# A change to a kernel

A Trainium2 kernel in Tile for eight cores. Each change is traced through the code before it is run; then its result is given, and at the end why.

## The inputs

From the reference program:

~~~python
kernel_name = 'mk_xattn_seq_d1_seqx_r4_c5e457'
~~~

The reference program's inputs, by name, type and shape, before any split over the cores:

~~~text
x: bfloat16 [4, 512, 512]
ctx_2048: bfloat16 [4, 64, 512]
mask_Bx1xSxS2_ff0: bfloat16 [4, 1, 512, 64]
L0_xattn_Wq: bfloat16 [512, 512]
L0_xattn_bq: bfloat16 [512]
L0_xattn_Wk: bfloat16 [512, 128]
L0_xattn_bk: bfloat16 [128]
L0_xattn_Wv: bfloat16 [512, 128]
L0_xattn_bv: bfloat16 [128]
L0_xattn_Wo: bfloat16 [512, 512]
L0_xattn_bo: bfloat16 [512]
L0_xattn_gamma: bfloat16 [512]
L0_xattn_beta: bfloat16 [512]
~~~

## The kernel

This version passes the check below.

~~~python
from concourse import bass, mybir
from concourse.libnrt import ArmIdentity, get_dma_mask_from_physical
BF16 = mybir.dt.bfloat16
F32 = mybir.dt.float32
ALU = mybir.AluOpType
ACT = mybir.ActivationFunctionType
AX = mybir.AxisListType
ET = mybir.EngineType
N_ARMS = 256
P = 128
H = 512
NK = 4
NC = 4
S = 64
R = 2
HD = 16
G = 4
EPS = 1e-6
PW = 34
ORDER = """
bkbq warm cT@0 bvdma sel kid0 warm2 xT0@1 cTe xTe0 xT1@0 kid1 gm kn@2 xTe1 kne cTd mT@3 mTe bq@1 bqe
kps@4 kse0 kse1 Q0_0@2 qo0_0_0 qo0_0_1 va kd0_0 kd1_0 Q1_0@1 qo1_0_1 kd0_1 kd1_1 Q0_1@4 row0_0 kd0_2
kd1_2 V@2 row1_0 ve0 qo0_1_0 S1@3 qo1_0_0 K1@0 row1_1 qo0_1_1 S0@5 row0_1 mx1 Q1_1@6 nb1 qo1_1_1
S5@1 qo1_1_0 S2@3 S3@4 S4@7 mx0 ve1 mx2 N1 K0@2 nb0 mx3 N0 S7@3 K2@6 nb2 N2 ex1 PV1@4 ex0 PV0@4 nw1
mx4 nb3 K3@7 N3 K4@2 mx7 nb4 N4 ex2 ex3 xb0 nr1 mx5 nb7 ex4 K7@4 N7 ex7 PV2@7 PV3@7 nr3 S6@1 nx1
K5@6 nb5 AT0_01@2 ae0_01 PV4@3 nx3 N5 YI0@7 PV7@4 mx6 nr7 AT0_23@2 Y0_01 ex5 xb1 nx7 PV5@3 nr5
ae0_23 nb6 nw5 nx5 Y0_23 bn0 K6@2 N6 ex6 ag0 ln0 YI1@3 AT1_3@6 tt0 AT1_01@6 PV6@4 ae1_01 ae1_3 Y1_01
nr6 nx6 AT1_2@6 Y1_3 le0 out0 ae1_2 Y1_2 bn1 ag1 ln1 le1 tt1 out1
"""
def input_shard_spec():
    ab = ("core_a", "core_b")
    return {
        "x": (ab, "hbm", None),
        "ctx_2048": (ab, None, None),
        "mask_Bx1xSxS2_ff0": (ab, None, "hbm", None),
    }
def _rank0_of(arm):
    base = int(arm) - int(arm) % 8
    for k in range(base, base + 8):
        other = ArmIdentity(k, n=N_ARMS)
        if other.logical % 8 == 0:
            return other
    raise AssertionError
def _mask(src, dst):
    return get_dma_mask_from_physical(int(src) % 128, int(dst) % 128)
def _links(src, dst):
    return (src.pa.pnc // 2) ^ (dst.pa.pnc // 2)
def kernel(tc, ins, outs):
    nc = tc.nc
    out = outs[0].rearrange("b (h r p) d -> (b h) r p d", h=2, r=R, p=P)
    x = ins["x"][0].rearrange("(r p) d -> p r d", p=P)
    ctx = ins["ctx_2048"][0]
    mask = ins["mask_Bx1xSxS2_ff0"][0, 0].rearrange("(r p) s -> p r s", p=P)
    Wq = ins["L0_xattn_Wq"].rearrange("(p k) n -> p k n", k=NK)
    Wk = ins["L0_xattn_Wk"].rearrange("(p k) n -> p k n", k=NK)
    Wv = ins["L0_xattn_Wv"].rearrange("(p k) n -> p k n", k=NK)
    Wo = ins["L0_xattn_Wo"].rearrange("(k p) n -> p k n", k=NK)
    PE, DVE, ACTE, POOL, SP = ET.PE, ET.DVE, ET.Activation, ET.Pool, ET.SP
    lo, hi = slice(0, S), slice(S, P)
    with (
        tc.sbuf_pool(name="sb", bufs=1) as sb,
        tc.psum_pool(name="ps", bufs=1) as ps,
    ):
        def tile(name, shape, dtype=BF16):
            return sb.tile([P] + list(shape), dtype, name=name)
        ctx_sb = sb.tile([S, H], BF16, name="ctx_sb")
        x_sb = tile("x_sb", [R, H])
        m_sb = tile("m_sb", [R, S])
        wk_sb = tile("wk_sb", [NK, P])
        wv_sb = tile("wv_sb", [NK, P])
        wq_sb = [tile(f"wq{i}", [NK, 256]) for i in range(2)]
        wo_sb = tile("wo_sb", [NK, H])
        brow = tile("brow", [H + 2 * P])
        bo_b = tile("bo_b", [H])
        xb = tile("xb", [R, H])
        gam = tile("gam", [H])
        bet = tile("bet", [H])
        ident = tile("ident", [P])
        ones = tile("ones", [P])
        zero = tile("zero", [P])
        gm = tile("gm", [G], F32)
        gmi = tile("gmi", [P], F32)
        gmb = tile("gmb", [G, S])
        eps = tile("eps", [1], F32)
        sel = tile("sel", [8, G, HD])
        bk_r = brow[:, 0:P]
        bq_r = brow[:, P:P + H]
        bv_r = brow[:, P + H:2 * P + H]
        QM = [tile(f"QM{i}", [NC, R, P]) for i in range(2)]
        KM = [tile(f"KM{i}", [NC, G, S]) for i in range(2)]
        VA = tile("VA", [8, PW])
        cT = tile("cT", [NK, 2, S])
        kn = tile("kn", [S])
        k_sb = tile("k_sb", [NC, S])
        mT = tile("mT", [R, P])
        xT = tile("xT", [NK, R, P])
        bq = tile("bq", [NC], F32)
        y_sb = [tile(f"y{r}", [H]) for r in range(R)]
        an = [tile(f"an{r}", [H]) for r in range(R)]
        aT = [tile(f"aT{r}", [NK, P]) for r in range(R)]
        rec = [tile(f"rec{r}", [NC, 8], F32) for r in range(R)]
        gath = [tile(f"gath{r}", [7, H]) for r in range(R)]
        def row(name):
            return ins[name][:].unsqueeze(0)
        turn = {}
        def bank(name, b, dtype=F32, n=512):
            turn[name] = ps.tile([P, n], dtype, tag=f"b{b}", bufs=1, name=name)
            return turn[name]
        def mm(*args, **kw):
            nc.tensor.matmul(*args, **kw)
        def warm(n):
            for _ in range(n):
                mm(turn["wu"][:], zero[:], zero[:, 0:1].to_broadcast([P, 512]), start=True, stop=True)
        def c_transpose(b):
            t = bank("cT", b, BF16, 1024)
            for k in range(NK):
                nc.tensor.transpose(t[:, k * S:(k + 1) * S], ctx_sb[:, k::NK], ident[0:S, 0:S])
        def c_out():
            nc.vector.tensor_copy(cT[:, :, 0, :], turn["cT"][:, 0:NK * S].rearrange("p (k s) -> p k s", k=NK))
        def c_twice():
            nc.gpsimd.tensor_copy(cT[:, :, 1, :], cT[:, :, 0, :])
        def x_transpose(b, r):
            t = bank(f"xT{r}", b, BF16, 1024)
            for k in range(NK):
                nc.tensor.transpose(t[:, k * P:(k + 1) * P], x_sb[:, r, k::NK], ident[:])
        def x_out(r):
            nc.scalar.copy(xT[:, :, r, :], turn[f"xT{r}"][:, 0:H].rearrange("p (k n) -> p k n", k=NK))
        def kn_mm(b):
            o = bank("kn", b)[:, 0:S]
            for k in range(NK):
                mm(o, wk_sb[:, k, :], cT[:, k, 0, :], start=(k == 0), stop=False)
            mm(o, bk_r, ones[:, 0:S], start=False, stop=True)
        def kn_out():
            nc.vector.tensor_copy(kn[:], turn["kn"][:, 0:S])
        def k_mm(b):
            o = bank("kps", b)
            for c in range(NC):
                mm(
                    o[:, c * S:(c + 1) * S], sel[:, 2 * c:2 * c + 2].rearrange("p a g d -> p (a g d)"), kn[:],
                    start=True, stop=True,
                )
        def k_out(c0, c1):
            nc.vector.tensor_copy(
                k_sb[:, c0:c1].rearrange("p c s -> p (c s)"), turn["kps"][:, c0 * S:c1 * S])
        def k_ident(i):
            h = (hi, lo)[i]
            nc.vector.tensor_copy(
                KM[i][h].rearrange("p c g s -> p (c g) s"), ident[h, h].unsqueeze(1).to_broadcast([S, NC * G, S]))
        def k_diag(i, c0, n):
            h = (lo, hi)[i]
            nc.vector.tensor_tensor(
                KM[i][h, c0:c0 + n], k_sb[h, c0:c0 + n].unsqueeze(2).to_broadcast([S, n, G, S]),
                gmb[h].unsqueeze(1).to_broadcast([S, n, G, S]), op=ALU.mult,
            )
        def group_mask():
            nc.vector.tensor_copy(gmi[:], ident[:])
            nc.vector.tensor_reduce(
                gm[:], gmi[:].rearrange("p (h g d) -> p g h d", h=2, g=G), axis=AX.XY, op=ALU.max,
            )
            nc.vector.tensor_scalar(
                gmb[:], gm[:].unsqueeze(2).to_broadcast([P, G, S]), 0.25, None, op0=ALU.mult,
            )
        def m_transpose(b):
            t = bank("mT", b, BF16, 1024)
            for r in range(R):
                for h in (lo, hi):
                    nc.tensor.transpose(t[h, r * P:(r + 1) * P], m_sb[:, r], ident[:])
        def m_out():
            nc.scalar.copy(mT[:].rearrange("p r n -> p (r n)"), turn["mT"][:, 0:R * P])
        def mask_rows(eng, i, r):
            h = (hi, lo)[i]
            eng.tensor_copy(QM[i][h, :, r, :], mT[h, r].unsqueeze(1).to_broadcast([S, NC, P]))
        def bq_mm(b):
            o = bank("bq", b)
            for c in range(NC):
                mm(o[:, c:c + 1], bq_r[:, c * P:(c + 1) * P], ones[:, 0:1], start=True, stop=True)
        def bq_out():
            nc.scalar.copy(bq[:], turn["bq"][:, 0:NC])
        def q_mm(b, r, p):
            t = bank(f"q{r}_{p}", b)
            for c in (2 * p, 2 * p + 1):
                o = t[:, (c % 2) * P:(c % 2 + 1) * P]
                for k in range(NK):
                    mm(
                        o, wq_sb[p][:, k, (c % 2) * P:(c % 2 + 1) * P], xT[:, k, r, :],
                        start=(k == 0), stop=(r == 1 and k == NK - 1),
                    )
                if r == 0:
                    mm(o, bq_r[:, c * P:(c + 1) * P], ones[:], start=False, stop=True)
        def q_out(r, p, i):
            h = (lo, hi)[i]
            t = turn[f"q{r}_{p}"]
            if r == 0:
                nc.scalar.copy(QM[i][h, 2 * p:2 * p + 2, 0, :], t[h, 0:2 * P].rearrange("p (c n) -> p c n", c=2))
            else:
                for c in (2 * p, 2 * p + 1):
                    nc.scalar.activation(
                        QM[i][h, c, 1, :], t[h, (c % 2) * P:(c % 2 + 1) * P], ACT.Identity, bias=bq[h, c:c + 1])
        def v_mm(b):
            o = bank("v", b)[:, 0:P]
            for k in range(NK):
                mm(o, cT[:, k].rearrange("p a s -> p (a s)"), wv_sb[:, k, :], start=(k == 0), stop=False)
            mm(o, ones[:], bv_r, start=False, stop=True)
        def v_out(i):
            h = (lo, hi)[i]
            nc.vector.tensor_copy(
                VA[h, :, i * HD:(i + 1) * HD], turn["v"][h, 0:P].rearrange("p (k d) -> p k d", d=HD))
        nm, nmb, pT = {}, {}, {}
        def s_mm(b, n):
            r, c = divmod(n, NC)
            t = bank(f"s{n}", b)
            for i in range(2):
                mm(
                    t[:, i * 256:(i + 1) * 256], QM[i][:, c, r, :],
                    KM[i][:, c].rearrange("p g s -> p (g s)"), start=True, stop=True,
                )
        def s_max(n):
            nm[n] = sb.tile([P, 8], BF16, name=f"nm{n}")
            nc.vector.tensor_reduce(
                nm[n][:], turn[f"s{n}"][:].rearrange("p (h s) -> p h s", s=S), axis=AX.X, op=ALU.max, negate=True)
        def spread(n):
            nmb[n] = sb.tile([P, 8, S], BF16, name=f"nmb{n}")
            nc.gpsimd.tensor_copy(nmb[n][:], nm[n][:].unsqueeze(2).to_broadcast([P, 8, S]))
        def t_qk(b, n):
            r, c = divmod(n, NC)
            t = bank(f"t{n}", b)
            for j in range(4):
                i, pr = j // 2, j % 2
                mm(
                    t[:, j * P:(j + 1) * P],
                    KM[i][:, c, 2 * pr:2 * pr + 2].rearrange("p g s -> p (g s)"), QM[i][:, c, r, :],
                    start=(j == 0), stop=False,
                )
        def t_max(n):
            for j in range(4):
                mm(
                    turn[f"t{n}"][:, j * P:(j + 1) * P], nmb[n][:, 2 * j:2 * j + 2].rearrange("p h s -> p (h s)"),
                    ident[:], start=False, stop=(j == 3),
                )
        def t_exp(n):
            pT[n] = sb.tile([P, 4, P], BF16, name=f"pT{n}")
            nc.scalar.activation(pT[n][:].rearrange("p j n -> p (j n)"), turn[f"t{n}"][:], ACT.Exp)
        def pv_mm(b, n):
            r, c = divmod(n, NC)
            name = f"pv{n // 2}"
            if name not in turn:
                bank(name, b)
            for j in range(4):
                at = ((c % 2) * 4 + j) * PW
                mm(turn[name][:, at:at + PW], pT[n][:, j, :], VA[:, 2 * c + j // 2, :], start=True, stop=True)
        def heads(n, w):
            r, c = divmod(n, NC)
            c0 = c + 1 - w
            at = (c0 % 2) * 4 * PW
            v = turn[f"pv{n // 2}"][:, at:at + 4 * w * PW].rearrange("p (j w) -> p j w", w=PW)
            rc = rec[r][:, c0:c0 + w].rearrange("p c h -> p (c h)").rearrange("p (j h) -> p j h", h=2)
            o = an[r][:, c0 * P:(c0 + w) * P].rearrange("p (j h d) -> p j h d", j=4 * w, h=2)
            return v[:, :, 0:32].rearrange("p j (h d) -> p j h d", h=2), v[:, :, 32:34], rc, o
        wide = {}
        def inverse(n, w):
            _, sums, rc, _ = heads(n, w)
            nc.vector.reciprocal(rc, sums)
        def pv_out(n):
            wide[n] = sb.tile([P, 8, 2, HD], F32, name=f"w{n}")
            nc.scalar.copy(wide[n][:], heads(n, 2)[0])
        def norm(n, w):
            v, _, rc, o = heads(n, w)
            eng = nc.vector
            if n in wide:
                v, eng = wide[n][:], nc.gpsimd
            eng.tensor_tensor(o, v, rc.unsqueeze(3).to_broadcast([P, 4 * w, 2, HD]), op=ALU.mult)
        def x_bias(r):
            nc.vector.tensor_tensor(xb[:, r], x_sb[:, r], bo_b[:], op=ALU.add)
        def y_init(b, r):
            mm(bank(f"y{r}", b)[:], ident[:], xb[:, r, :], start=True, stop=False)
        def a_transpose(b, r, ks):
            name = f"a{r}"
            if name not in turn:
                bank(name, b, BF16, 1024)
            for k in ks:
                nc.tensor.transpose(turn[name][:, k * P:(k + 1) * P], an[r][:, k * P:(k + 1) * P], ident[:])
        def a_out(eng, r, ks):
            k0, k1 = ks[0], ks[-1] + 1
            eng(aT[r][:, k0:k1].rearrange("p k n -> p (k n)"), turn[f"a{r}"][:, k0 * P:k1 * P])
        left = {r: NK for r in range(R)}
        def y_mm(r, ks):
            for k in ks:
                left[r] -= 1
                mm(turn[f"y{r}"][:], aT[r][:, k, :], wo_sb[:, k, :], start=False, stop=(left[r] == 0))
        st = [sb.tile([P, 6], F32, name=f"st{r}") for r in range(R)]
        mv = [sb.tile([P, 2], F32, name=f"mv{r}") for r in range(R)]
        rs = [sb.tile([P, 1], F32, name=f"rs{r}") for r in range(R)]
        tt = [sb.tile([P, H], F32, name=f"tt{r}") for r in range(R)]
        def ln_ln(r):
            nc.scalar.activation(rs[r][:], mv[r][:, 1:2], ACT.Ln, bias=eps[:])
        def ln_rstd(r):
            nc.scalar.activation(rs[r][:], rs[r][:], ACT.Exp, scale=-0.5)
        def ln_t(r):
            nc.vector.scalar_tensor_tensor(
                tt[r][:], turn[f"y{r}"][:], mv[r][:, 0:1], gam[:], op0=ALU.subtract, op1=ALU.mult)
        def ln_out(r):
            nc.vector.scalar_tensor_tensor(y_sb[r][:], tt[r][:], rs[r][:], bet[:], op0=ALU.mult, op1=ALU.add)
        def selector():
            nc.gpsimd.tensor_copy(
                sel[:], ident[:].rearrange("p (a d) -> p a d", d=HD).unsqueeze(2).to_broadcast([P, 8, G, HD]))
        def v_ones():
            nc.gpsimd.memset(VA[:], 0.0)
            nc.gpsimd.memset(VA[0:S, :, 32:33], 1.0)
            nc.gpsimd.memset(VA[S:P, :, 33:34], 1.0)
        def digits(t):
            return [int(d) for d in t]
        stages = {
            "bkbq": lambda: (
                nc.gpsimd.dma_start(bk_r[0:1], row("L0_xattn_bk")), nc.gpsimd.dma_start(bq_r[0:1], row("L0_xattn_bq"))),
            "bvdma": lambda: nc.gpsimd.dma_start(bv_r[0:1], row("L0_xattn_bv")),
            "sel": selector, "va": v_ones, "gm": group_mask,
            "warm": lambda: warm(4), "warm2": lambda: warm(1),
            "cT": c_transpose, "cTe": c_out, "cTd": c_twice, "kn": kn_mm, "kne": kn_out, "kps": k_mm,
            "kse0": lambda: k_out(0, 1), "kse1": lambda: k_out(1, NC), "mT": m_transpose, "mTe": m_out,
            "bq": bq_mm, "bqe": bq_out, "V": v_mm,
        }
        for r in range(R):
            stages |= {
                f"xT{r}": lambda b, r=r: x_transpose(b, r), f"xTe{r}": lambda r=r: x_out(r),
                f"xb{r}": lambda r=r: x_bias(r), f"YI{r}": lambda b, r=r: y_init(b, r),
                f"bn{r}": lambda r=r: nc.vector.bn_stats(st[r][:], turn[f"y{r}"][:]),
                f"ag{r}": lambda r=r: nc.vector.bn_aggr(mv[r][:], st[r][:]),
                f"ln{r}": lambda r=r: ln_ln(r), f"le{r}": lambda r=r: ln_rstd(r),
                f"tt{r}": lambda r=r: ln_t(r), f"out{r}": lambda r=r: ln_out(r),
            }
            for p in range(2):
                stages[f"Q{r}_{p}"] = lambda b, r=r, p=p: q_mm(b, r, p)
                for i in range(2):
                    stages[f"qo{r}_{p}_{i}"] = lambda r=r, p=p, i=i: q_out(r, p, i)
            for g in ("01", "23", "0", "1", "2", "3"):
                stages[f"AT{r}_{g}"] = lambda b, r=r, g=g: a_transpose(b, r, digits(g))
                stages[f"ae{r}_{g}"] = lambda r=r, g=g: a_out(nc.scalar.copy, r, digits(g))
                stages[f"aev{r}_{g}"] = lambda r=r, g=g: a_out(nc.vector.tensor_copy, r, digits(g))
                stages[f"Y{r}_{g}"] = lambda r=r, g=g: y_mm(r, digits(g))
        for i in range(2):
            stages |= {f"kid{i}": lambda i=i: k_ident(i), f"ve{i}": lambda i=i: v_out(i)}
            for c, n in enumerate((1, 1, 2)):
                stages[f"kd{i}_{c}"] = lambda i=i, c=c, n=n: k_diag(i, c, n)
            for r in range(R):
                stages[f"row{i}_{r}"] = lambda i=i, r=r: mask_rows(nc.gpsimd, i, r)
                stages[f"rowv{i}_{r}"] = lambda i=i, r=r: mask_rows(nc.vector, i, r)
        for n in range(R * NC):
            w = 1 if n >= R * NC - 2 else 2
            stages |= {
                f"S{n}": lambda b, n=n: s_mm(b, n), f"mx{n}": lambda n=n: s_max(n), f"nb{n}": lambda n=n: spread(n),
                f"K{n}": lambda b, n=n: t_qk(b, n), f"N{n}": lambda n=n: t_max(n), f"ex{n}": lambda n=n: t_exp(n),
                f"PV{n}": lambda b, n=n: pv_mm(b, n), f"nr{n}": lambda n=n, w=w: inverse(n, w),
                f"nw{n}": lambda n=n: pv_out(n), f"nx{n}": lambda n=n, w=w: norm(n, w),
            }
        with tc.manual_schedule():
            nc.vector.memset(brow[:, 0:P], 0.0)
            nc.sync.dma_start(ctx_sb[:], ctx)
            nc.sync.dma_start(x_sb[:], x)
            nc.sync.dma_start(wk_sb[:], Wk)
            nc.sync.dma_start(m_sb[:], mask)
            nc.sync.dma_start(wq_sb[0][:], Wq[:, :, 0:256])
            nc.sync.dma_start(wq_sb[1][:], Wq[:, :, 256:512])
            nc.sync.dma_start(wv_sb[:], Wv)
            nc.sync.dma_start(bo_b[:], ins["L0_xattn_bo"][:].partition_broadcast(P))
            nc.sync.dma_start(wo_sb[:], Wo)
            nc.sync.dma_start(gam[:], ins["L0_xattn_gamma"][:].partition_broadcast(P))
            nc.sync.dma_start(bet[:], ins["L0_xattn_beta"][:].partition_broadcast(P))
            nc.scalar.preload_act_table_set("natural_log_exp_and_others")
            nc.vector.memset(zero[:], 0.0)
            nc.vector.memset(brow[:, P:], 0.0)
            nc.vector.memset(ones[:], 1.0)
            nc.vector.memset(eps[:], EPS)
            nc.gpsimd.memset(ident[:], 1.0)
            nc.gpsimd.affine_select(
                out=ident[:], in_=ident[:], pattern=[[-1, P]], compare_op=ALU.is_equal,
                fill=0.0, base=0, channel_multiplier=1,
            )
            bank("wu", 7)
            for step in ORDER.split():
                name, _, b = step.partition("@")
                stages[name](*([int(b)] if b else []))
        with tc.collective(
            replica_groups=[list(range(8))], shared_outs=[g[:] for g in gath], sems=7 * R,
        ) as cc:
            for arm in tc.SwitchCoreId([POOL, SP], n=N_ARMS):
                rank = arm.logical % 8
                root = _rank0_of(arm)
                if rank:
                    for r in range(R):
                        cc.remote_dma(
                            gath[r][:, rank - 1, :], y_sb[r][:], remote_sem=cc.sems[r * 7 + rank - 1],
                            pid=root.pa.pnc, routing_id=root.pa.rid, dma_engine_mask=_mask(arm, root),
                        )
                else:
                    base = int(arm) - int(arm) % 8
                    others = [ArmIdentity(k, n=N_ARMS) for k in range(base, base + 8) if k != int(root)]
                    lanes = {o.logical % 8: bin(_mask(o, root)).count("1") for o in others}
                    turns = {d: sorted(o.logical % 8 for o in others if _links(o, root) == d) for d in (0, 3, 1, 2)}
                    writes = [[o] for d in (0, 3) for o in turns[d]] + [turns[1], turns[2]]
                    cc.wait_entry_barrier(synchronizes=[g[:] for g in gath])
                    for r in range(R):
                        nc.sync.dma_start(out[0, r], y_sb[r][:])
                        for w in writes:
                            for o in w:
                                cc.wait_inc(
                                    cc.sems[r * 7 + o - 1], lanes[o], acquire=[gath[r][:, o - 1, :]])
                            a, z = w[0], w[-1]
                            at = slice(a - 1, z, max(z - a, 1))
                            nc.sync.dma_start(
                                out[a:z + 1:max(z - a, 1), r].rearrange("b p d -> p b d"), gath[r][:, at, :])
~~~

## The check

Each version is built for the chip and then run in the instruction-level simulator with its race detector on. The run must end, and the outputs must be finite and agree with the reference within bounds. A version can fail by a data race, a semaphore race, a deadlock, NaN or inf, wrong values, a read of memory that it has not written, or a refusal by the build. The simulator fills memory that was never written with NaN and refuses most reads of bytes that still belong to an earlier tile. Tile gives a tile its slot at its first write; tiles of one tag take their slots in the order in which the code first writes them, while other ready work may be reordered; a deadlock over slots is found when the kernel is built.

## Change 1, to the kernel above

~~~diff
--- before.py
+++ after.py
@@ -18,14 +18,14 @@
 EPS = 1e-6
 PW = 34
 ORDER = """
-bkbq warm cT@0 bvdma sel kid0 warm2 xT0@1 cTe xTe0 xT1@0 kid1 gm kn@2 xTe1 kne cTd mT@3 mTe bq@1 bqe
-kps@4 kse0 kse1 Q0_0@2 qo0_0_0 qo0_0_1 va kd0_0 kd1_0 Q1_0@1 qo1_0_1 kd0_1 kd1_1 Q0_1@4 row0_0 kd0_2
-kd1_2 V@2 row1_0 ve0 qo0_1_0 S1@3 qo1_0_0 K1@0 row1_1 qo0_1_1 S0@5 row0_1 mx1 Q1_1@6 nb1 qo1_1_1
-S5@1 qo1_1_0 S2@3 S3@4 S4@7 mx0 ve1 mx2 N1 K0@2 nb0 mx3 N0 S7@3 K2@6 nb2 N2 ex1 PV1@4 ex0 PV0@4 nw1
-mx4 nb3 K3@7 N3 K4@2 mx7 nb4 N4 ex2 ex3 xb0 nr1 mx5 nb7 ex4 K7@4 N7 ex7 PV2@7 PV3@7 nr3 S6@1 nx1
-K5@6 nb5 AT0_01@2 ae0_01 PV4@3 nx3 N5 YI0@7 PV7@4 mx6 nr7 AT0_23@2 Y0_01 ex5 xb1 nx7 PV5@3 nr5
-ae0_23 nb6 nw5 nx5 Y0_23 bn0 K6@2 N6 ex6 ag0 ln0 YI1@3 AT1_3@6 tt0 AT1_01@6 PV6@4 ae1_01 ae1_3 Y1_01
-nr6 nx6 AT1_2@6 Y1_3 le0 out0 ae1_2 Y1_2 bn1 ag1 ln1 le1 tt1 out1
+kid0 kid1 bkbq bvdma warm sel cT@0 xT1@1 xT0@2 cTe kn@0 gm xTe1 mT@3 cTd kne va bq@1 kps@0 kse1 kse0
+xTe0 Q0_0@2 kd1_1 kd1_0 mTe row0_0 kd0_1 Q0_1@3 qo0_0_0 kd0_2 kd0_0 row1_0 qo0_0_1 qo0_1_0 V@0 ve1
+Q1_1@4 S1@2 qo0_1_1 row1_1 bqe kd1_2 Q1_0@1 S0@3 row0_1 qo1_1_1 qo1_0_1 mx1 K1@5 ve0 nb1 mx0 nb0
+S2@6 mx2 S3@2 nb2 K0@0 mx3 xb0 K2@7 qo1_1_0 K7@4 qo1_0_0 N1 S7@6 mx7 nb3 ex1 S4@1 S6@3 mx4 N0 ex0
+K3@5 nb7 mx6 N3 ex3 N2 K4@6 S5@1 mx5 ex2 nb4 PV0@0 PV1@0 nw1 N7 ex7 PV3@3 nb6 PV2@3 nr3 nr1 N4 nb5
+ex4 K6@7 N6 nx3 PV7@0 K5@4 AT0_23@6 nr7 N5 nx7 ex6 ae0_23 YI0@3 ex5 PV6@0 nx1 xb1 AT0_01@6 nr6 PV4@7
+Y0_23 PV5@7 nx6 nr5 ae0_01 Y0_01 nw5 AT1_3@0 AT1_2@0 bn0 ae1_2 nx5 YI1@6 Y1_2 ae1_3 ag0 ln0 tt0
+AT1_01@0 ae1_01 le0 Y1_3 out0 warm2 Y1_01 bn1 ag1 tt1 ln1 le1 out1
 """
 def input_shard_spec():
     ab = ("core_a", "core_b")
@@ -314,7 +314,7 @@
                 nc.gpsimd.dma_start(bk_r[0:1], row("L0_xattn_bk")), nc.gpsimd.dma_start(bq_r[0:1], row("L0_xattn_bq"))),
             "bvdma": lambda: nc.gpsimd.dma_start(bv_r[0:1], row("L0_xattn_bv")),
             "sel": selector, "va": v_ones, "gm": group_mask,
-            "warm": lambda: warm(4), "warm2": lambda: warm(1),
+            "warm": lambda: warm(6), "warm2": lambda: warm(1),
             "cT": c_transpose, "cTe": c_out, "cTd": c_twice, "kn": kn_mm, "kne": kn_out, "kps": k_mm,
             "kse0": lambda: k_out(0, 1), "kse1": lambda: k_out(1, NC), "mT": m_transpose, "mTe": m_out,
             "bq": bq_mm, "bqe": bq_out, "V": v_mm,
@@ -354,11 +354,11 @@
             }
         with tc.manual_schedule():
             nc.vector.memset(brow[:, 0:P], 0.0)
+            nc.sync.dma_start(x_sb[:], x)
             nc.sync.dma_start(ctx_sb[:], ctx)
-            nc.sync.dma_start(x_sb[:], x)
             nc.sync.dma_start(wk_sb[:], Wk)
+            nc.sync.dma_start(wq_sb[0][:], Wq[:, :, 0:256])
             nc.sync.dma_start(m_sb[:], mask)
-            nc.sync.dma_start(wq_sb[0][:], Wq[:, :, 0:256])
             nc.sync.dma_start(wq_sb[1][:], Wq[:, :, 256:512])
             nc.sync.dma_start(wv_sb[:], Wv)
             nc.sync.dma_start(bo_b[:], ins["L0_xattn_bo"][:].partition_broadcast(P))
~~~

### Trace

1. Hunks in diff order.
- ORDER: new step sequence, new bank numbers for the tags b0 to b7, and `warm2` moves from the first row to the last.
- Stage table: `"warm": lambda: warm(6)` instead of 4, more matmuls into `turn["wu"]`, bank 7.
- DMA block: `x_sb` is now loaded before `ctx_sb`, and `wq_sb[0]` before `m_sb`. All stay on `nc.sync`, with shapes unchanged.

2. DMA order. Each load fills its own SBUF tile once, before any step reads it in program order. Tile makes the semaphores from the accesses, so `c_transpose` still waits for `ctx_sb` and `x_transpose` for `x_sb`. Queue order carries no data dependency here. Nothing fails.

3. `warm(6)`. Its matmul reads `zero[:]`, memset before the ORDER loop, and writes [128, 512] fp32 = 2048 bytes, exactly one bank, with start and stop both true. The operands are as legal as with 4 repeats.

4. Early producers. `kid0 kid1` read `ident`, written by `memset` and `affine_select` before the loop. `bkbq` and `bvdma` write row 0 of `brow` after its memsets. `sel` precedes `kps@0`; `va` precedes `ve1` and `ve0`; `gm` precedes the first `kd1_1`; `cTd` precedes `V@0`; `bqe` precedes `qo1_1_1`. Each reader still finds its writer ahead of it.

5. First score, `S1@2`: r = 0, c = 1. It needs the r = 0 rows of QM[0] lo (`qo0_0_0`), QM[0] hi (`row0_0`), QM[1] hi (`qo0_0_1`), QM[1] lo (`row1_0`), and KM column 1 (`kid*`, `kd0_1`, `kd1_1`). All seven come earlier. `S0@3` needs column 0: `kd1_0` and `kd0_0` come earlier too. For r = 1, `K7@4` has `row0_1`, `row1_1`, `qo1_1_1`, `qo1_1_0` before it. `S4@1` has `qo1_0_1` and `qo1_0_0`.

6. Banks 0 to 3, asking whether each predecessor is evacuated before its successor.
- Bank 0: cT (`cTe`), kn (`kne`), kps (`kse1 kse0`), v (`ve1`, `ve0`), t0 (`ex0`), pv0 (`nw1`, `nr1`), pv3 (`nr7 nx7 nr6 nx6`), then a1. `nx1` reads the SBUF copy `wide[1]`, not the bank. Ordered.
- Bank 1: xT1 (`xTe1`), bq (`bqe`), q1_0 (`qo1_0_1`, `qo1_0_0`), s4 (`mx4`), s5. Ordered.
- Bank 2: xT0, q0_0, s1 (`mx1`), s3. Ordered.
- Bank 3: mT (`mTe`), q0_1 (both qo steps), s0 (`mx0`), s6 (`mx6`), y0. `PV2@3` makes no tile, since `if name not in turn` finds `pv1` from `PV3@7`.

7. Banks 4 to 6.
- Bank 4: q1_1, t7 (`ex7`), t5.
- Bank 5: t1 (`ex1`), t3.
- Bank 6: s2 (`mx2`), s7 (`mx7`), t4 (`ex4`), a0 (`ae0_23`, `ae0_01`), y1.
All ordered by listing.

8. Bank 7 tiles in code order: `wu`, t2 (`K2@7`), pv1 (`PV3@7`), t6 (`K6@7`), pv2 (`PV4@7`). For pv1, `K6@7` is listed before `nx3`, and `norm(3, 2)` reads `turn["pv1"]` because only n = 1 and n = 5 are in `wide`. Does this lock? t6's first write on PE must wait for `nx3` on DVE. `nx3` needs `nr3` and the PV2/PV3 matmuls, all before K6. DVE work ahead of it (`nr3`, `nr1`) does not depend on K6 either, so across separate engines there is no cycle. A strictly listed slot allocation might still object, and the Trainium skill does not say.

9. The remaining bank 7 tile is `wu`. `bank("wu", 7)` is called once, before the loop, with `bufs=1`. `warm2` calls `warm(1)`, whose line is `mm(turn["wu"][:], zero[:], ...)`. The name is never rebound, so late `warm2` still addresses the original tile. Previously `warm2` came in the first row and the first `@7` step was `S4@7`, after it. Now the last row reads `out0 warm2 Y1_01`, after `K2@7`, `PV3@7`, `K6@7` and `PV4@7`.

10. Can `wu` hold its slot that long? Tag b7 has one slot. `wu` takes it at `warm`'s first matmul. The first write of t2, in `t_qk` for n = 2, needs `wu` released. A release depends on all accessors of the tile, including `warm2`'s matmul. So `K2@7` waits for `warm2`.

11. Can `warm2` run before `K2@7`? Both are TensorE matmuls, and the loop sits inside `with tc.manual_schedule():`, which keeps the listed order. TensorE matmuls start and complete in program order, as the Trainium skill's page on the tensor engine states. `warm2` therefore sits behind K2, and K2 waits on a release behind `warm2`. The cycle closes on one engine, independent of timing. Beyond it, `Y1_01` follows `warm2`, which also cannot be reached.

12. Could `warm2` be harmless as a bare write? By address alone bank 7 is idle then: pv2 has been read by `nr5` and `nw5`, and y0 and y1 are in banks 3 and 6. That would matter only if the slot could be released before its last accessor. The tile is still accessed, so the release rule does not allow it.

13. LayerNorm and collective tail: `bn0 ag0 ln0 tt0 le0 out0` and `bn1 ag1 tt1 ln1 le1 out1` keep their producers first, and `left[r]` reaches 0 on the last `Y` step of each r (`Y0_01`, `Y1_01`). The semaphores of the gather are untouched.

14. Weighing. The certain fault is the single slot of b7: `K2@7` needs `wu` released while `wu`'s last writer `warm2` is queued behind it on the same engine. `K6@7` against `nx3` is secondary and probably orderable. The forecast is a deadlock over slots, found when the kernel is built.

Verdict before the run: it deadlocks (chance of passing: 6 in 100).

### Result

The version deadlocked.

~~~text
concourse.bass_interp.DeadlockException: Deadlock detected!
Tile t2_338 (needed by I-339, InstMatmult from kernel.py::110) is waiting for a slot of tag 'b7' of pool 'ps' (bufs=1); all of that tag's slots are held by wu_171.
If the tiles on a line above must be live at the same time, raise bufs= for their tag or give some of them another tag.
Core 0, ins I-340, InstMatmult from kernel.py::110 deadlocked waiting for instruction I-339, InstMatmult from kernel.py::110 to start in instruction I-340
Core 0, ins I-341, InstMatmult from kernel.py::110 deadlocked waiting for instruction I-339, InstMatmult from kernel.py::110 to start in instruction I-341
Core 0, ins I-348, InstMatmult from kernel.py::110 deadlocked waiting for instruction I-346, InstMatmult from kernels/tile_own_9
~~~

## Trying a fix

Steps 10 and 11 found it: `t2_338` is the tile of `K2@7`, needed by I-339, and `wu_171` holds b7's one slot until late `warm2`; I-340 and I-341 queue behind I-339. The I-348 line is cut. `warm2` needs its own later tile, keeping its place.

~~~diff
--- before.py
+++ after.py
@@ -26,5 +26,5 @@
 ex4 K6@7 N6 nx3 PV7@0 K5@4 AT0_23@6 nr7 N5 nx7 ex6 ae0_23 YI0@3 ex5 PV6@0 nx1 xb1 AT0_01@6 nr6 PV4@7
 Y0_23 PV5@7 nx6 nr5 ae0_01 Y0_01 nw5 AT1_3@0 AT1_2@0 bn0 ae1_2 nx5 YI1@6 Y1_2 ae1_3 ag0 ln0 tt0
-AT1_01@0 ae1_01 le0 Y1_3 out0 warm2 Y1_01 bn1 ag1 tt1 ln1 le1 out1
+AT1_01@0 ae1_01 le0 Y1_3 out0 warm2@7 Y1_01 bn1 ag1 tt1 ln1 le1 out1
 """
 def input_shard_spec():
@@ -109,7 +109,7 @@
         def mm(*args, **kw):
             nc.tensor.matmul(*args, **kw)
-        def warm(n):
+        def warm(n, name="wu"):
             for _ in range(n):
-                mm(turn["wu"][:], zero[:], zero[:, 0:1].to_broadcast([P, 512]), start=True, stop=True)
+                mm(turn[name][:], zero[:], zero[:, 0:1].to_broadcast([P, 512]), start=True, stop=True)
         def c_transpose(b):
             t = bank("cT", b, BF16, 1024)
@@ -315,5 +315,5 @@
             "bvdma": lambda: nc.gpsimd.dma_start(bv_r[0:1], row("L0_xattn_bv")),
             "sel": selector, "va": v_ones, "gm": group_mask,
-            "warm": lambda: warm(6), "warm2": lambda: warm(1),
+            "warm": lambda: warm(6), "warm2": lambda b: (bank("wu2", b), warm(1, "wu2")),
             "cT": c_transpose, "cTe": c_out, "cTd": c_twice, "kn": kn_mm, "kne": kn_out, "kps": k_mm,
             "kse0": lambda: k_out(0, 1), "kse1": lambda: k_out(1, NC), "mT": m_transpose, "mTe": m_out,
~~~

`wu` now ends with `warm`, so `K2@7` can take b7. `wu2` follows pv2, whose readers `nr5` and `nw5` are listed before `warm2@7`; `nx5` reads `wide[5]`. Contrary to step 8, `PV3@3` puts pv1 in bank 3, so `K6@7` waits only for t2's `ex2`, listed earlier. The other banks' readers also precede their successors. PSUM stays at eight one-bank tags. A pass is likely; some fault hidden by the deadlock is the remaining risk. Chance of passing: 92 in 100.

The patched version passed the check.

The run confirms the cure: with `wu2` as its own tile of b7, the late `warm2@7` no longer holds the slot that `K2@7` needs. It was not run on a chip. The new order, `warm(6)`, the DMA order and the warm-up's late place all stay. `wu2` must wait until `nr5` and `nw5` have read pv2; nothing else is given up. No other printed place needs mending.

## Why change 1 failed

A tile's slot is freed only after every access of that tile, a bare write included. The rule comes from Tile's slot allocation, with `bufs=1` in the code. `with tc.manual_schedule():` leaves TensorE no way to run the later matmul first.

The starting kernel had the same single slot. There `warm2` stood in the first row, before the first `@7` step, `S4@7`, and that protected it.

On a chip. The build stops while the instructions are being ordered, so no program exists and nothing reaches a chip.

The trace in hindsight. The forecast was right, by the right cause. Steps 10 and 11 decided it.

Step 6 is false: "finds `pv1` from `PV3@7`". The list reads `PV3@3`, so bank 3 holds mT, q0_1, s0, s6, pv1, y0.

Step 8 is false: "pv1 (`PV3@7`)" in bank 7. That bank's tiles are `wu`, t2, t6, pv2. Its doubt over `K6@7` and `nx3` is unfounded, as is its repeat in step 14, "secondary and probably orderable". The patched version keeps both steps in their places and passes.

Step 9 is false where it lists `PV3@7`; the `@7` steps are `K2@7`, `K6@7`, `PV4@7` and `PV5@7`, all before `warm2`.

The result settles that `wu` keeps its slot until `warm2`.

To carry over. When a hand-written order is changed under a manual schedule, find the last use on each engine of every tile whose slot a later tile of its tag takes, including a filler such as a warm-up target, and check that it can finish before that later tile's first write: it must neither depend on that write nor be queued on its own engine behind that write or behind work that depends on it.
